# A change to a kernel

A Trainium2 kernel in raw Bass. Each change is traced through the code before it is run; then its result is given, and at the end why.

## The inputs

From the reference program:

~~~python
kernel_name = 'mk_audio_tower_d2_tok_audfeat256_r4_5712c7'
~~~

The reference program's inputs, by name, type and shape:

~~~text
x: float32 [16, 750, 64]
L0_tok_W_in: float32 [2, 64, 64]
L0_tok_b_in: float32 [2, 64]
L0_tok_W_out: float32 [2, 64, 64]
L0_tok_b_out: float32 [2, 64]
L0_tok_core_diag: float32 [64]
L0_tok_conv_filter: float32 [15]
L0_attn_W_Q: float32 [64, 64]
L0_attn_W_K: float32 [64, 64]
L0_attn_W_V: float32 [64, 64]
L0_ffn_Wq_pk: float32 [64, 512]
L0_ffn_pk_keys: float32 [2, 64, 8, 32]
L0_ffn_Wq: float32 [64, 512]
L0_ffn_keys_table: float32 [32768, 64]
L0_ffn_values_table: float32 [32768, 64]
L0_ffn_Wo: float32 [512, 64]
L1_attn_Wk: float32 [64, 64]
L1_attn_Wq: float32 [64, 64]
L1_attn_Wv: float32 [64, 64]
L1_attn_Wlr: float32 [64, 1]
L1_attn_blr: float32 [1]
L1_attn_Ws: float32 [2, 64, 64]
L1_attn_bs: float32 [2, 64]
L1_ffn_W1: float32 [64, 256]
L1_ffn_b1: float32 [256]
L1_ffn_Wg: float32 [256, 8]
L1_ffn_bg: float32 [8]
L1_ffn_Wd: float32 [8, 256, 64]
L1_ffn_bd: float32 [8, 64]
~~~

## The kernel

This version passes the check below. Parts that the changes do not touch are left out, as marked.

~~~python
from contextlib import ExitStack
import numpy as np
import concourse.bass as bass
from concourse import mybir
F32 = mybir.dt.float32
U32 = mybir.dt.uint32
U16 = mybir.dt.uint16
BF16 = mybir.dt.bfloat16
ALU = mybir.AluOpType
ACT = mybir.ActivationFunctionType
AX_X = mybir.AxisListType.X
B, S_IN, D = 16, 750, 64
TAPS, STRIDE = 15, 2
PAD = TAPS // 2
S = (S_IN + 2 * PAD - TAPS) // STRIDE + 1
P = 125
NT = S // P
HALF = S_IN // 2
TWOS = (TAPS + 1) // 2
H, K, SUB = 8, 16, 64
NKV = SUB * SUB
RUNS = [(a, K // (a + 1)) for a in range(K // 2)]
TAIL_AT = sum(n for _, n in RUNS)
CAND = TAIL_AT + K - K // 2
OFFS = [sum(n for _, n in RUNS[:i]) for i in range(len(RUNS))]
STARTS = OFFS + [TAIL_AT + i for i in range(K - K // 2)]
LATE = 3
CHUNKS = NKV // 128
STEPS = H * CHUNKS
SPREAD_LAG, SUM_LAG, RING = 2, 6, 6
SLOTS = STEPS + SUM_LAG
FACTORS = 4
PREPARED_EVERY, LATER_FROM = 2, 30
PIECE = 8
PIECES = STEPS // PIECE
PIECE_RING = 4
I1S = 32
GROUPS = SUB // I1S
TAG = 256
# ... lines 40 to 45 stand in the diff
FILL_FIRST = (4, 12, 30)
FILL_SECOND = (18, 14, 30)
FILL_VO, FILL_QUERY, FIRST_HEAD = (2, 2, 2), 2, 4
STEPS_A = (5, 5, 5, 5, 5, 5, 5, 4)
STEPS_B = (5, 5, 5, 5, 5, 5, 4, 3)
NEXT_FROM = 6
LATE_PIECES = 4
FILL_LAST = (1, 2)
PICKS_INSIDE = (3, 3, 3, 3, 3, 2, 0, 0)
OWN = sum(FILL_VO) + FILL_QUERY + FIRST_HEAD + sum(STEPS_A[:NEXT_FROM]) + sum(STEPS_B[:NEXT_FROM])
EARLY = sum(STEPS_A[NEXT_FROM:]) + sum(STEPS_B[NEXT_FROM:]) + sum(FILL_LAST)
AHEAD = sum(FILL_PREPARE) + sum(FILL_GRADIENT) + sum(FILL_FIRST) + sum(FILL_SECOND)
assert EARLY + AHEAD + OWN == SLOTS, (EARLY, AHEAD, OWN, SLOTS)
assert EARLY + AHEAD - SUM_LAG >= (H - LATE) * CHUNKS
# ... lines 60 to 76 stand in the diff
            j -= LATER_FROM - FACTORS * PREPARED_EVERY
        elif j >= FACTORS * PREPARED_EVERY:
            return None
        n, odd = divmod(j, PREPARED_EVERY)
        n += FACTORS
        return divmod(n, FACTORS) if odd == 0 and n < H * FACTORS else None
ORDER = Schedule()
HID, E = 256, 8
PAIR = 2
PAIR_STEPS = PAIR * NT // 2
EPS = 1e-5
LOWEST = -3.0e38
LR, WD, GEPS = 1e-3, 1e-2, 1e-8
ALR_SCALE = 0.1 * 2.0 / D
class Alone:
    def __init__(self, engine, passed):
        self.engine, self.passed = engine, passed
    def wait_ge(self, semaphore, value):
        self.engine.wait_ge(semaphore, value)
        if not isinstance(value, int):
            self.engine.sem_inc(self.passed, 1)
def tower(nc, xT, w_tok, b_tok, core, taps, w_rope, w_v, pk_q, pk_keys, w_q, kv_table,
          w_o, m_k, m_q, m_v, m_lr, m_blr, m_params, m_b, m_w1T, f_w1, f_b1, f_wg, f_bg, f_wd,
          f_bd, c_rope, c_decay, c_mask, c_ident, c_iota, c_runs, c_keys, c_hot, c_spread, out):
    with ExitStack() as ctx:
        def sb(name, shape, dt=F32):
            return ctx.enter_context(nc.sbuf_tensor(name, shape, dt))
        def bank(name, n=1):
            return ctx.enter_context(nc.psum_tensor(name, [128, n, 512], F32))
        def sem(name):
            return ctx.enter_context(nc.semaphore(name))
        ident = sb("ident", [128, 128])
# ... lines 109 to 171 left out
        rest = front[0:P, 0:2 * H * SUB].rearrange("p (g k) -> p g k", k=SUB)
        cand = sb("cand", [P, H, CAND])
        crest = front[0:P, 2 * H * SUB:2 * H * SUB + H * CAND].rearrange("p (h c) -> p h c", c=CAND)
        f16 = sb("f16", [P, H, K])
        pos = sb("pos", [P, H, K], U32)
        picks = sb("picks", [P, 2 * SUB * K])
# ... lines 178 to 181 left out
        ex = sb("ex", [P, 2 * H, SUB])
        store = sb("store", [128, 18508])
        held = [0]
        def hold(parts, n):
            at = held[0]
            held[0] += n
            assert held[0] <= 18508
            return store[0:parts, at:held[0]]
        table = hold(128, PIECE_RING * PIECE * 2 * D).rearrange("p (r c d) -> p r c d", r=PIECE_RING, c=PIECE)
        first_of = hold(128, H * S).rearrange("p (h s) -> p h s", h=H)
        second_of = hold(128, GROUPS * H * S // 2).bitcast(BF16).rearrange("p (g h s) -> p g h s", g=GROUPS, h=H)
        ranksT = hold(128, H * S // 2).bitcast(BF16).rearrange("p (h s) -> p h s", h=H)
        ranks = hold(P, NT * H * SUB).bitcast(BF16).rearrange("p (t h k) -> p t h k", t=NT, h=H)
# ... lines 195 to 207 stand in the diff
        n2T_now = halves[0:D, S:2 * S]
        vo = shared[0:P, 4 * S:].rearrange("p (j d) -> p j d", j=NT)
        oT = two_q[D:128, 0:S]
        prob_odd = sb("prob_odd", [P, 2, S])
# ... lines 212 to 235 left out
        mi8 = sb("mi8", [P, PAIR * NT, 8], U32)
        mif = sb("mif", [P, PAIR * NT])
        c8 = sb("c8", [P, PAIR * NT, E])
        pkq_s = store[0:D // 2, 6144:7168].rearrange("p (g d) -> p g d", d=D)
        pkk_s = store[0:D // 2, 7168:8192].rearrange("p (g d) -> p g d", d=SUB)
        hot_s = store[:, 0:CHUNKS * 128]
        spread_s = store[:, CHUNKS * 128:CHUNKS * 128 + CHUNKS // GROUPS * 128]
        work = bank("work", 2)
# ... lines 244 to 250 stand in the diff
            frec ediff part_step wgt_done kept vo_mm vo_done q_mm
            q_done s_mm s_masked s_max s_exp s_rec s_norm pT_mm pT_done half_mm half_done turned_mm o_mm h2_done h2_kept queries_sent
            mq_done x0_mm x0_done alr_done z_mm sig_done silu_a x_done dd_a d_done err_a g2_done dz2_done
# ... lines 254 to 260 stand in the diff
        piece_in = [sem(f"piece_in{r}") for r in range(PIECE_RING)]
        first_loads = [(wtok_s, w_tok), (bias_s, b_tok), (core_s[:, 0:1], core), (ident, c_ident), (taps_s, taps)]
        loads = [(pkq_s, pk_q), (pkk_s, pk_keys), (wrope_s, w_rope), (wv_s, w_v), (halves[D:128], c_rope.rearrange("d k j s -> d (k j s)")), (decay, c_decay), (mask, c_mask), (iota, c_iota),
                 (runs, c_runs), (keys_f, c_keys),
# ... lines 265 to 274 left out
        def tile(t):
            return slice(t * P, (t + 1) * P)
        flat = store[:]
        used = [0]
        def tail(parts, *shape):
            at = used[0]
            used[0] += int(np.prod(shape))
            assert used[0] <= 18508
# ... lines 283 to 311 left out
        def _(sp):
# ... lines 313 to 315 left out
            def keep(b):
# ... lines 317 to 321 left out
                nc.sync.sem_inc(s["saved"], 1)
            load_x(0)
            for dst, src in first_loads[0::2]:
                nc.sync.dma_start(dst[:], src).then_inc(s["loaded_first"], 16)
            for dst, src in loads:
                nc.sync.dma_start(dst[:], src).then_inc(s["loaded"], 16)
            nc.sync.dma_start(hot_s, c_hot).then_inc(s["hot_in"], 16)
            nc.sync.dma_start(spread_s, c_spread).then_inc(s["hot_in"], 16)
            nc.sync.sem_inc(s["saved"], 1)
            nc.sync.sem_inc(s["sent"], 1)
# ... lines 332 to 359 left out
            def send(p):
# ... lines 361 to 365 left out
                nc.sync.sem_inc(s["sent"], 1)
# ... lines 367 to 370 left out
            nc.sync.sem_inc(s["t_x"], 2)
            nc.sync.sem_inc(s["t_h3"], 1)
# ... lines 373 to 380 left out
        def _(pool):
            pool = Alone(nc.gpsimd, s["pool_waits"])
            nc.gpsimd.memset(mixed[:], 0.0)
            nc.gpsimd.memset(x0[:], 1.0)
            nc.gpsimd.memset(x1[:], 1.0)
            nc.gpsimd.memset(eps[:], EPS)
            nc.gpsimd.memset(grads[:], 0.0)
            nc.gpsimd.memset(edge[:], 1.0 - K)
# ... lines 389 to 395 stand in the diff
                nc.gpsimd.wait_ge(s["begun"], b + 1)
                nc.gpsimd.sem_inc(s["pool_waits"], 1)
                for i in range(STEPS):
                    weigh(i)
        @block.tensor
        def _(pe):
            pe = Alone(nc.tensor, s["pe_waits"])
            mm, tr = nc.tensor.matmul, nc.tensor.transpose
            def turned(dst, done, of=nrm):
                for t in range(NT):
                    last = tr(dst[0:D, tile(t)], of[:, t, :], ident[0:P, 0:P])
                last.then_inc(done, 1)
            slot = [0]
            def fill(b, n):
# ... lines 410 to 423 stand in the diff
                    elif k == 1:
                        last = mm(to[:, tile(t)], firsts[:, t, h].rearrange("p a i -> p (a i)"), ident[0:P, 0:P], start=True, stop=True)
# ... lines 426 to 442 stand in the diff
                if 0 <= i < STEPS:
                    h, c = i // CHUNKS, i % CHUNKS
                    n = i // PIECE
                    if i % PIECE == 0:
                        pe.wait_ge(piece_in[n % PIECE_RING], 16 * (n // PIECE_RING + 1))
                    if c == 0 and h >= 1:
                        pe.wait_ge(s["acc_done"], b * H + h)
                    pe.wait_ge(s["weighed"], i + 1)
                    last = mm(accu[:, 0, 0:S], table[:, n % PIECE_RING, i % PIECE, :], dense_w[:, i % RING, :],
                              start=(c == 0), stop=(c == CHUNKS - 1))
# ... lines 453 to 461 stand in the diff
                    last = mm(sims[0:D, ph // H, (ph % H) * SUB:(ph % H + 1) * SUB], pkq_s[:, ph, :], pkk_s[:, ph, :],
                              start=True, stop=True)
                last.then_inc(s["fold_mm"], 1)
                pe.wait_ge(s["fold_done"], 1)
            def prepare(b, fills=()):
# ... lines 467 to 470 left out
                for n, rhs in enumerate((x_in[:], tok[:, 0], tok[:, 1])):
# ... lines 472 to 475 left out
                    mm(work[:, 0, 0:HALF], wtok_s[:, n], rhs, start=True, stop=True).then_inc(s["tok_mm"], 1)
                    between()
                pe.wait_ge(s["tok_act"], b * 4 + 3)
                for c in range(2):
                    half = slice(c * D, (c + 1) * D)
                    last = mm(work[:, c, 0:HALF], wtok_s[half, 3], tok[half, 0], start=True, stop=True)
# ... lines 482 to 521 left out
            def similarities(b, t):
                if t == 0:
                    pe.wait_ge(s["nT_done"], b * 2 + 2)
                else:
                    pe.wait_ge(s["sim_kept"], b * NT + t)
                    pe.wait_ge(s["pick_step"], (b * NT + (t - 1)) * PICK_STEPS + 3)
# ... lines 528 to 531 left out
            def attention(b, following):
# ... lines 533 to 548 left out
                def queries(h):
                    mm(work[0:D, 0, 0:S], wq_s[:, h], halves[:, S:2 * S], start=True, stop=True).then_inc(s["q_mm"], 1)
                def scores(h):
# ... lines 552 to 554 left out
                    for i, dst in enumerate((sims[0:P, 0, 0:P], sims[0:P, 0, P:S], sims[0:P, 1, 0:S])):
                        last = mm(dst, qT[:, h % 2, tile(i)], kvT[:, h, 0:(i + 1) * P], start=True, stop=True)
                    last.then_inc(s["s_mm"], 1)
                def mix(h):
                    pe.wait_ge(s["pT_done"], b * H + h + 1)
                    for j in range(NT):
                        last = mm(work[D:128, 0, j * P:S], vo[:, j, h * D:(h + 1) * D], pT[:, min(j, 1), (0, 0, 2 * P)[j]:(S, 2 * P, S)[j]],
                                  start=(h == 0 and j == 0), stop=(h == H - 1 and j == NT - 1), skip_group_check=True)
# ... lines 563 to 565 left out
                if following:
                    pe.wait_ge(s["sim_kept"], b * NT + 2 * NT)
# ... lines 568 to 570 left out
                for h in range(H):
                    if h + 1 >= H - LATE and h + 1 < H:
                        pe.wait_ge(s["acc_done"], b * H + h + 2)
                    if h == NEXT_FROM and following:
                        count_anew()
                        begin(b + 1)
                    if h + 1 < H:
                        scores(h + 1)
# ... lines 579 to 586 stand in the diff
                    if h >= 1:
                        mix(h - 1)
                    if h + 1 >= H - LATE and h + 1 < H:
                        outputs(h + 1)
                        pe.wait_ge(s["vo_done"], b * (NT + LATE) + NT + h + 2 - (H - LATE))
                    pe.wait_ge(s["s_norm"], b * H + h + 1)
                    for c, (half, at) in enumerate(BLOCKS):
                        if c == 3:
                            if h < NEXT_FROM:
                                fill(b, STEPS_B[h])
                            elif following:
                                fill(b + 1, STEPS_B[h])
                            pe.wait_ge(s["half_done"], b * (H + 1) + h + 1)
                        last = tr(work[0:P, 1, c % 3 * P:(c % 3 + 1) * P], prob[h % 2][:, half, at:at + P], ident[0:P, 0:P])
# ... lines 601 to 613 left out
            def gradient(b, following):
# ... lines 615 to 624 left out
                mm(work[D:128, 0, 0:S], mlrb[:], n3T[:], start=True, stop=True).then_inc(s["x0_mm"], 1)
                between()
                pe.wait_ge(s["x0_done"], b + 1)
                mm(work[0:D, 0, 0:S], params[0:D, 0, :], x0[0:D, :], start=True, stop=True).then_inc(s["z_mm"], 1)
# ... lines 629 to 631 left out
                mm(sims[0:D, 1, 0:S], params[0:D, 1, :], x1[0:D, :], start=True, stop=True).then_inc(s["z_mm"], 1)
                between()
                pe.wait_ge(s["dz2_done"], b + 1)
                mm(work[D:128, 1, 0:S], w1T_s[:], dz[:, 1, :], start=True, stop=True).then_inc(s["dx_mm"], 1)
                between()
                pe.wait_ge(s["dz_done"], b + 1)
                for l in range(2):
                    for t in range(NT):
                        dst = (work[0:P, 0], sims[0:P, 1])[l]
                        tr(dst[:, t * D:(t + 1) * D], (x0, x1)[l][0:D, tile(t)], ident[0:D, 0:D])
                        last = tr(dst[:, 192 + t * D:192 + (t + 1) * D], dz[:, l, tile(t)], ident[0:D, 0:D])
# ... lines 643 to 645 left out
                for l in range(2):
                    for t in range(NT):
                        last = mm(work[0:D + 1, 1, l * D:(l + 1) * D], xt[:, l, t, :], dzt[:, l, t, :],
                                  start=(t == 0), stop=(t == NT - 1))
# ... lines 650 to 656 stand in the diff
                    nc.tensor.sem_inc(piece_in[r], -(16 * PIECES // PIECE_RING))
            def begin(b):
                nc.tensor.sem_inc(s["begun"], 1)
                pe.wait_ge(s["wgt_done"], b * NT + NT)
                for k in range(FACTORS):
                    factor(b, 0, k)
            def ahead(b, behind):
                prepare(b, FILL_PREPARE)
                similarities(b, 0)
                if behind:
                    pe.wait_ge(s["sim_kept"], b * NT + 1)
                    gradient(b - 2, True)
                else:
                    fill(b - 1, sum(FILL_GRADIENT))
                fill(b - 1, FILL_FIRST[0])
                similarities(b, 1)
                fill(b - 1, sum(FILL_FIRST[1:]) + FILL_SECOND[0])
                similarities(b, 2)
                fill(b - 1, sum(FILL_SECOND[1:]))
            def retrieve(p, chosen):
# ... lines 677 to 679 left out
                for c in range(PAIR):
                    last = mm(sims[0:D, c, 0:S], upd[:, 2, 0:D], x0_p[:, c, :], start=True, stop=True)
# ... lines 682 to 685 left out
                for c in range(PAIR):
                    last = mm(sims[0:D, c, 0:S], upd[:, 2, D:2 * D], x1_p[:, c, :], start=True, stop=True)
# ... lines 688 to 702 left out
                for half, dst in ((1, sims), (0, work)):
                    for c in range(PAIR):
                        last = mm(dst[:, c, 0:S], fw1_s[:, half * 128:(half + 1) * 128], nT_p[:, c, :], start=True, stop=True)
                    last.then_inc(s["h_mm"], 1)
            def logits(p):
                pe.wait_ge(s["h_act"], p * 2 + 2)
                for n in range(PAIR * NT):
                    dst = accu[0:P, 0, n * E:(n + 1) * E]
                    for c in range(HID // 128):
                        last = mm(dst, hid[:, c, n // NT, tile(n % NT)], fwg_s[:, c, :], start=(c == 0), stop=(c == HID // 128 - 1))
                last.then_inc(s["lg_mm"], 1)
            def experts(p, k):
                pe.wait_ge(s["y_bias"], p * PAIR_STEPS + (k + 1))
                for n in range(2 * k, 2 * k + 2):
                    dst = dense[0:P, n % 2, :]
                    for c in range(HID // 128):
                        last = mm(dst, hid[:, c, n // NT, tile(n % NT)], fwd_s[:, c, :], start=(c == 0), stop=(c == HID // 128 - 1))
# ... lines 720 to 722 left out
            nc.tensor.sem_inc(s["piece_out"], PIECE_RING)
            nc.tensor.sem_inc(s["g_done"], 1)
            nc.tensor.sem_inc(s["h2_done"], 1)
            prepare(0)
            for t in range(NT):
# ... lines 728 to 734 stand in the diff
                attention(b, True)
                ahead(b + 2, True)
            attention(B - 2, True)
            fill(B - 1, sum(FILL_PREPARE))
            gradient(B - 2, True)
            fill(B - 1, sum(FILL_FIRST) + sum(FILL_SECOND))
            attention(B - 1, False)
            gradient(B - 1, False)
            nc.tensor.sem_inc(s["y_bias"], 1)
# ... lines 744 to 752 left out
        def _(act):
            act = Alone(nc.scalar, s["act_waits"])
            fn = nc.scalar.activation
            tables_used = {}
            def table_for(function):
                column = tables_used.setdefault(function, len(tables_used))
                fn(spare[:, column:column + 1], eps[0:1, 0:1], function)
            def deviation(n, var_ready, std_done, to=std, of=mv):
                act.wait_ge(var_ready, n)
                fn(to[:], of[:, :, 1], ACT.Sqrt, bias=eps[:, 0:1]).then_inc(std_done, 1)
            def keep(b):
# ... lines 764 to 767 left out
                nc.scalar.copy(h1_now[:], h1[:])
                nc.scalar.copy(n2T_now, n2T[0:D]).then_inc(s["kept"], 1)
            slot = [0]
            def fill(b, n):
                for j in range(slot[0], slot[0] + n):
                    dense_slot(b, j)
# ... lines 774 to 801 stand in the diff
                    act.wait_ge(s["piece_out"], b * PIECES + PIECE_RING + (h + 1) * (CHUNKS // PIECE))
                    nc.scalar.copy(kvT[:, h, :], accu[:, 0, 0:S]).then_inc(s["acc_done"], 1)
            def prepare(b, fills=(), behind=False):
                fills = iter(fills)
# ... lines 806 to 812 left out
                for n, dst in enumerate((0, 1, 0)):
                    act.wait_ge(s["tok_mm"], b * 4 + n + 1)
                    fn(tok[:, dst], work[:, 0, 0:HALF], ACT.Tanh, bias=bias_s[:, n:n + 1]).then_inc(s["tok_act"], 1)
# ... lines 816 to 819 left out
                fn(mixed[0:D, PAD:PAD + S_IN].rearrange("d (c t) -> d c t", c=2), work[0:D, :, 0:HALF], ACT.Tanh,
                   bias=bias_s[0:D, 3:4])
                fn(mixed[D:128, PAD - 1:PAD - 1 + S_IN].rearrange("d (c t) -> d c t", c=2), work[D:128, :, 0:HALF], ACT.Tanh,
                   bias=bias_s[D:128, 3:4]).then_inc(s["tok_act"], 1)
# ... lines 824 to 826 left out
                nc.scalar.copy(nT, work[0:D, 1, 0:S]).then_inc(s["nT_done"], 1)
# ... lines 828 to 830 left out
                nc.scalar.copy(v_s[:].rearrange("p t d -> p (t d)"), sims[0:P, 1, 0:NT * D]).then_inc(s["v_done"], 1)
# ... lines 832 to 835 left out
                nc.scalar.copy(n2T[D:128], work[0:D, 1, 0:S]).then_inc(s["nT_done"], 1)
            def keep_similarities(b, t):
                act.wait_ge(s["sim_mm"], b * NT + t + 1)
                nc.scalar.copy(rest.rearrange("p g k -> p (g k)"), sims[0:P].rearrange("p c k -> p (c k)")).then_inc(s["sim_kept"], 1)
            def soften(b, t):
# ... lines 841 to 844 left out
                fn(wgt[:], wgt[:], ACT.Exp).then_inc(s["fexp"], 1)
            def attention(b, soften_next=None):
                for j in range(NT):
                    act.wait_ge(s["vo_mm"], b * (NT + LATE) + j + 1)
                    nc.scalar.copy(vo[:, j, 0:(H - LATE) * D], work[0:P, 0, 0:(H - LATE) * D]).then_inc(s["vo_done"], 1)
# ... lines 850 to 863 left out
                for h in range(H):
# ... lines 865 to 877 left out
                    if h + 1 >= H - LATE and h + 1 < H:
                        act.wait_ge(s["vo_mm"], b * (NT + LATE) + NT + h + 2 - (H - LATE))
                        nc.scalar.copy(vo[:, :, (h + 1) * D:(h + 2) * D], work[0:P, 1, 0:NT * D].rearrange("p (j d) -> p j d", d=D)).then_inc(s["vo_done"], 1)
                    act.wait_ge(s["half_mm"], b * H + h + 1)
                    nc.scalar.copy(pT[:, 0, :], work[0:P, 1, 0:S]).then_inc(s["half_done"], 1)
# ... lines 883 to 887 left out
                    nc.scalar.copy(pT[:, 1, :], work[0:P, 1, 0:S]).then_inc(s["pT_done"], 1)
                act.wait_ge(s["turned_mm"], b + 1)
                nc.scalar.copy(oT, work[D:128, 0, 0:S]).then_inc(s["half_done"], 1)
# ... lines 891 to 893 left out
            def gradient(b, following, behind=False):
# ... lines 895 to 901 left out
                nc.scalar.copy(n3T[:], sims[0:D, 1, 0:S]).then_inc(s["nTm_done"], 1)
                between()
                act.wait_ge(s["x0_mm"], b + 1)
                nc.scalar.copy(x0[0:D, :], work[0:D, 0, 0:S]).then_inc(s["x0_done"], 1)
                between()
                fn(sg[:, 2, :], work[D:128, 0, 0:S], ACT.Sigmoid, bias=mblr_s[D:128, 0:1]).then_inc(s["alr_done"], 1)
                nc.scalar.copy(n3T[:], sims[0:D, 1, 0:S]).then_inc(s["mq_done"], 1)
                for l, z in enumerate((work[0:D, 0, 0:S], sims[0:D, 1, 0:S])):
                    act.wait_ge(s["z_mm"], b * 2 + l + 1)
                    fn(sg[:, l, :], z, ACT.Sigmoid, bias=mb_s[:, l:l + 1]).then_inc(s["sig_done"], 1)
# ... lines 912 to 914 left out
                for l, src in enumerate((work[0:P, 0], sims[0:P, 1])):
                    nc.scalar.copy(xt[:, l, :, 0:D], src[:, 0:192].rearrange("p (t d) -> p t d", d=D))
                    last = nc.scalar.copy(dzt[:, l, :, :], src[:, 192:384].rearrange("p (t d) -> p t d", d=D))
                last.then_inc(s["t_done"], 1)
# ... lines 919 to 925 stand in the diff
                    keep_factor(b, 0, k)
            def ahead(b, behind):
                prepare(b, FILL_PREPARE, behind)
                keep_similarities(b, 0)
                if behind:
                    gradient(b - 2, True, True)
                else:
                    fill(b - 1, sum(FILL_GRADIENT))
# ... lines 934 to 942 left out
            def retrieve(p, chosen):
                for l in range(2):
                    act.wait_ge(s["t_z"], p * 2 + (l + 1))
                    fn(sg_p, sims[0:D, :, 0:S], ACT.Sigmoid).then_inc(s["t_sig"], 1)
# ... lines 947 to 951 left out
                fn(std_p, mv_p[:, :, 1], ACT.Sqrt, bias=eps[:, 0:1]).then_inc(s["t_std"], 1)
                act.wait_ge(s["t_turn"], p + 1)
                nc.scalar.copy(nT_p, sims[0:D, :, 0:S]).then_inc(s["t_nT"], 1)
                table_for(ACT.Gelu)
                for n, (half, src) in enumerate(((1, sims), (0, work))):
                    act.wait_ge(s["h_mm"], p * 2 + (n + 1))
                    fn(hid[:, half], src[:, :, 0:S], ACT.Gelu, bias=fb1_s[:, half:half + 1]).then_inc(s["h_act"], 1)
                table_for(ACT.Sigmoid)
            def exp_logits(p):
                table_for(ACT.Exp)
                act.wait_ge(s["lg_d"], p + 1)
                fn(e8[:], e8[:], ACT.Exp).then_inc(s["lg_exp"], 1)
            for dst, src in first_loads[1::2]:
                nc.scalar.dma_start(dst[:], src).then_inc(s["loaded_first"], 16)
# ... lines 966 to 976 left out
            nc.scalar.copy(hot[:].rearrange("p c d -> p (c d)"), hot_s).then_inc(s["hot_done"], 1)
# ... lines 978 to 994 left out
        def _(dve):
# ... lines 996 to 1022 left out
            def normalise_kept(b):
# ... lines 1024 to 1026 left out
                for t in range(NT):
                    last = v.tensor_scalar(nrm_m[:, t, :], h2[:, t, :], mv_m[:, t, 0:1], rstd_m[:, t:t + 1],
                                           ALU.subtract, ALU.mult)
                last.then_inc(s["ml_n"], 1)
            def prepare(b, picking=iter(()), behind=False):
# ... lines 1032 to 1034 left out
                v.scalar_tensor_tensor(tok[:, 1], tok[:, 1], core_s[:, 0:1], tok[:, 1], ALU.mult, ALU.mult).then_inc(s["tok_sq"], 1)
# ... lines 1036 to 1040 left out
                dve.wait_ge(s["h0_done"], b + 1)
                normalise(h0, b * 2 + 1, s["ln_stats"], s["ln_var"], s["ln_std"], s["ln_inv"], s["ln_n"])
                if isinstance(b, int) and b == 0:
                    dve.wait_ge(s["loaded"], ALL_LOADED)
# ... lines 1045 to 1051 stand in the diff
                    v.memset(wq_s[D:128], 0.0)
                    v.tensor_copy(simw[0:D], sims[0:D, 0])
                    v.tensor_copy(simw[D:128], sims[0:D, 1]).then_inc(s["fold_done"], 1)
                dve.wait_ge(s["qk_mm"], b + 1)
                v.tensor_tensor(qk, work[0:D, :, 0:S], rope_t[:, 0], ALU.mult).then_inc(s["rope_a"], 1)
                v.tensor_tensor(qk_b, sims[0:D, :, 0:S], rope_t[:, 1], ALU.mult).then_inc(s["rope_b"], 1)
# ... lines 1058 to 1063 left out
                for j, src in enumerate((work[0:P, 0], work[0:P, 1], sims[0:P, 0])):
                    last = v.tensor_tensor(ret[:, j, 0:S - j * P], src[:, 0:S - j * P], decay[:, 0:S - j * P], ALU.mult)
# ... lines 1066 to 1073 left out
            def pick_rows(b, t):
                n = b * NT + t + 1
                def at_step(k):
                    dve.wait_ge(s["pick_step"], b * (NT * PICK_STEPS) + (t * PICK_STEPS + k))
                dve.wait_ge(s["sim_kept"], n)
                for g in range(2 * H):
                    last = v.max(s16[:, g, 0:8], rest[:, g, :])
                last.then_inc(s["pick_step"], 1)
                at_step(1)
                yield
                v.tensor_tensor(ex[:], rest, s16[:, :, 0:1].broadcast_to([P, 2 * H, SUB]), ALU.subtract).then_inc(s["ediff"], 1)
# ... lines 1085 to 1096 left out
                last.then_inc(s["pick_step"], 1)
# ... lines 1098 to 1101 left out
                last.then_inc(s["pick_step"], 1)
# ... lines 1103 to 1107 left out
                v.tensor_tensor(cand[:, :, TAIL_AT:], s16[:, 0:H, K // 2:K],
                                s16[:, H:, 0:1].broadcast_to([P, H, K // 2]), ALU.add).then_inc(s["pick_step"], 1)
# ... lines 1110 to 1112 left out
                last.then_inc(s["pick_step"], 1)
# ... lines 1114 to 1118 left out
                last.then_inc(s["pick_step"], 1)
# ... lines 1120 to 1123 left out
                last.then_inc(s["pick_step"], 1)
# ... lines 1125 to 1130 left out
                last.then_inc(s["pick_step"], 1)
                at_step(8)
                v.tensor_tensor(over_k, pos[:].unsqueeze(2).broadcast_to([P, H, K, K]),
                                runs[:].unsqueeze(3).broadcast_to([P, H, K, K]), ALU.is_ge).then_inc(s["pick_step"], 1)
                yield
                at_step(9)
                v.tensor_reduce(over[:, :, 0:K], over_k, AX_X, ALU.add).then_inc(s["pick_step"], 1)
                yield
                at_step(10)
                v.scalar_tensor_tensor(less[:], over[:, :, 1:], float(K), over[:, :, 0:K], ALU.add,
                                       ALU.subtract).then_inc(s["pick_step"], 1)
                v.scalar_tensor_tensor(codes[:, :, 1], i16[:, H:], float(TAG),
                                       iota[:].unsqueeze(1).broadcast_to([P, H, K]), ALU.mult, ALU.add).then_inc(s["pick_step"], 1)
                at_step(11)
                v.scalar_tensor_tensor(codes[:, :, 0], i16[:, 0:H], float(TAG), less[:], ALU.mult,
                                       ALU.add).then_inc(s["pick_step"], 1)
                if t == 0 and not (isinstance(b, int) and b == 0):
                    dve.wait_ge(s["factors_out"], b)
                at_step(13)
                yield
                def ranks_of(h):
                    k = 14 + 3 * (h // 2)
                    v.tensor_tensor(hit, codes[:, h:h + 2].unsqueeze(3).broadcast_to([P, 2, 2, SUB, K]),
                                    keys[:].unsqueeze(1).unsqueeze(1).broadcast_to([P, 2, 2, SUB, K]),
                                    ALU.bitwise_xor).then_inc(s["pick_step"], 1)
                    at_step(k)
                    yield
                    v.tensor_tensor(hit[:, :, :, :, 0:K // 2], hit[:, :, :, :, 0:K // 2], hit[:, :, :, :, K // 2:],
                                    ALU.min).then_inc(s["pick_step"], 1)
                    at_step(k + 1)
                    v.tensor_reduce(ranks[:, t, h:h + 2, :].rearrange("p h (a i) -> p h a i", a=2), hit[:, :, :, :, 0:K // 2], AX_X,
                                    ALU.min).then_inc(s["pick_step"], 1)
# ... lines 1163 to 1174 left out
                v.tensor_tensor(left, left, esum[:, 1, :].unsqueeze(2).broadcast_to([P, H, SUB]),
                                ALU.mult).then_inc(s["part_step"], 1)
                parts(1)
                yield
                v.tensor_copy(seconds[:, t, :, :, 0], halves_of).then_inc(s["part_step"], 1)
                parts(2)
                v.tensor_tensor(halves_of, halves_of, seconds[:, t, :, :, 0], ALU.subtract).then_inc(s["part_step"], 1)
                parts(3)
                yield
                v.tensor_copy(seconds[:, t, :, :, 1], halves_of).then_inc(s["part_step"], 1)
                parts(4)
                v.tensor_tensor(seconds[:, t, :, :, 2], halves_of, seconds[:, t, :, :, 1], ALU.subtract).then_inc(s["wgt_done"], 1)
# ... lines 1187 to 1192 left out
            def attention(b, picking=iter(())):
                def softmax_max(h):
                    n = b * H + h + 1
                    dve.wait_ge(s["s_mm"], n)
                    v.tensor_tensor(prob[h % 2], sims[0:P, :, 0:S], mask[:], ALU.add).then_inc(s["s_masked"], 1)
# ... lines 1198 to 1219 left out
            def gradient(b, following, picking=iter(()), behind=False):
# ... lines 1221 to 1227 left out
                for l, (z, xin, xout) in enumerate(((work[0:D, 0, 0:S], x0[0:D], x1[0:D]), (sims[0:D, 1, 0:S], x1[0:D], x2[:]))):
# ... lines 1229 to 1232 left out
                    v.scalar_tensor_tensor(s_a[:, l, :], z, mb_s[:, l:l + 1], sg[:, l, :], ALU.add,
                                           ALU.mult).then_inc(s["silu_a"], 1)
# ... lines 1235 to 1237 left out
                    v.scalar_tensor_tensor(d_a[:, l, :], s_a[:, l, :], 1.0, sg[:, l, :], ALU.subtract,
                                           ALU.mult).then_inc(s["dd_a"], 1)
# ... lines 1240 to 1245 left out
                v.scalar_tensor_tensor(g2, x2[:], ALR_SCALE, sg[:, 2, :], ALU.mult, ALU.mult).then_inc(s["g2_done"], 1)
                dve.wait_ge(s["g2_done"], b + 1)
                dve.wait_ge(s["d_done"], b * 2 + 2)
                v.tensor_tensor(dz[:, 1, :], g2, d_a[:, 1, :], ALU.mult).then_inc(s["dz2_done"], 1)
# ... lines 1250 to 1253 left out
                v.tensor_tensor(dz[:, 0, :], g2, d_a[:, 0, :], ALU.mult).then_inc(s["dz_done"], 1)
# ... lines 1255 to 1267 left out
            def retrieve(p, chosen):
                for l, (xin, xout) in enumerate(((x0_p[0:D], x1_p[0:D]), (x1_p[0:D], x2_p))):
                    n = p * 2 + (l + 1)
                    dve.wait_ge(s["t_sig"], n)
                    v.tensor_tensor(silu_p, sims[0:D, :, 0:S], sg_p, ALU.mult).then_inc(s["t_silu"], 1)
# ... lines 1273 to 1303 left out
            def exponents(p):
# ... lines 1305 to 1308 left out
                v.tensor_tensor(lg, accu[0:P, 0, 0:PAIR * NT * E].rearrange("p (t e) -> p t e", e=E),
                                fbg_s[:].unsqueeze(1).broadcast_to([P, PAIR * NT, E]), ALU.add).then_inc(s["choice_step"], 1)
                dve.wait_ge(s["choice_step"], p * 10 + 1)
                v.tensor_reduce(lmax[:, 0, :], lg, AX_X, ALU.max).then_inc(s["choice_step"], 1)
                dve.wait_ge(s["choice_step"], p * 10 + 2)
                v.tensor_tensor(e8[:], lg, lmax[:, 0, :].unsqueeze(2).broadcast_to([P, PAIR * NT, E]),
                                ALU.subtract).then_inc(s["lg_d"], 1)
            def choose(p):
                n = p + 1
                dve.wait_ge(s["lg_exp"], n)
                v.tensor_reduce(lmax[:, 1, :], e8[:], AX_X, ALU.add).then_inc(s["choice_step"], 1)
                dve.wait_ge(s["choice_step"], p * 10 + 3)
                v.reciprocal(lmax[:, 2, :], lmax[:, 1, :]).then_inc(s["choice_step"], 1)
                dve.wait_ge(s["choice_step"], p * 10 + 4)
                v.tensor_tensor(p8[:], e8[:], lmax[:, 2, :].unsqueeze(2).broadcast_to([P, PAIR * NT, E]),
                                ALU.mult).then_inc(s["choice_step"], 1)
                dve.wait_ge(s["choice_step"], p * 10 + 5)
                for t in range(PAIR * NT):
                    last = v.max(m8[:, t, :], p8[:, t, :])
                last.then_inc(s["choice_step"], 1)
                dve.wait_ge(s["choice_step"], p * 10 + 6)
                for t in range(PAIR * NT):
                    last = v.max_index(mi8[:, t, :], m8[:, t, :], p8[:, t, :])
                last.then_inc(s["choice_step"], 1)
                dve.wait_ge(s["choice_step"], p * 10 + 7)
                v.tensor_copy(mif[:], mi8[:, :, 0]).then_inc(s["choice_step"], 1)
                dve.wait_ge(s["choice_step"], p * 10 + 8)
                v.tensor_tensor(c8[:], iota[:, 0:E].unsqueeze(1).broadcast_to([P, PAIR * NT, E]),
                                mif[:].unsqueeze(2).broadcast_to([P, PAIR * NT, E]), ALU.is_equal).then_inc(s["choice_step"], 1)
                dve.wait_ge(s["choice_step"], p * 10 + 9)
                v.tensor_tensor(c8[:], c8[:], p8[:], ALU.mult).then_inc(s["choice_step"], 1)
                dve.wait_ge(s["choice_step"], p * 10 + 10)
                dve.wait_ge(s["t_res"], n)
            def apply_choice(p, k):
# ... lines 1343 to 1349 left out
                v.tensor_tensor(wy, wy, c8[:, two, :].unsqueeze(3).broadcast_to([P, 2, E, D]), ALU.mult).then_inc(s["wy"], 1)
# ... lines 1351 to 1356 left out
            v.tensor_scalar(core_s[:, 1:2], core_s[:, 0:1], -1.0, None, ALU.mult).then_inc(s["upd_step"], 1)
            dve.wait_ge(s["upd_step"], 1)
# ... lines 1359 to 1384 left out
            v.tensor_scalar(upd[:, 0, :], grads[:], -1.0, None, ALU.mult).then_inc(s["upd_step"], 1)
            dve.wait_ge(s["upd_step"], 2)
            v.tensor_tensor(upd[:, 0, :], upd[:, 0, :], grads[:], ALU.max).then_inc(s["upd_step"], 1)
            dve.wait_ge(s["upd_step"], 3)
            v.tensor_scalar(upd[:, 0, :], upd[:, 0, :], GEPS, None, ALU.add).then_inc(s["upd_step"], 1)
            dve.wait_ge(s["upd_step"], 4)
            v.reciprocal(upd[:, 1, :], upd[:, 0, :]).then_inc(s["upd_step"], 1)
            dve.wait_ge(s["upd_step"], 5)
            v.scalar_tensor_tensor(upd[:, 1, :], upd[:, 1, :], LR, grads[:], ALU.mult, ALU.mult).then_inc(s["upd_step"], 1)
            dve.wait_ge(s["upd_step"], 6)
            v.scalar_tensor_tensor(upd[:, 2, :], params[:].rearrange("p l d -> p (l d)"), 1.0 - LR * WD, upd[:, 1, :],
                                   ALU.mult, ALU.subtract).then_inc(s["upd_done"], 1)
# ... lines 1397 to 1404 left out
def tables():
    f = np.float32
    inv = f(1.0) / f(10000.0) ** (np.arange(0, D, 2, dtype=f) / f(D))
    pos = np.arange(S, dtype=f)
    ang = (pos[:, None] * inv[None, :]).astype(f)
    base = (np.arange(0, D, 2, dtype=f) + f(0.4 * D)) / f(1.4 * D)
    scale = base[None, :] ** (pos[:, None] / f(512.0))
    rope = np.zeros((D, 2, 2, S), f)
    for n, by in enumerate((scale, f(1.0) / scale)):
        c, sn = (np.cos(ang) * by).T, (np.sin(ang) * by).T
        rope[:, 0, n] = np.concatenate([c, c])
        rope[:, 1, n] = np.concatenate([-sn, sn])
    ahead = np.arange(S)[None, :] - np.arange(P)[:, None]
    decay = np.where(ahead >= 0, f(0.96875) ** np.maximum(ahead, 0).astype(f), f(0)).astype(f)
    hidden = np.where(np.arange(P)[None, :] > np.arange(P)[:, None], f(LOWEST), f(0))
    mask = np.zeros((P, 2, S), f)
    mask[:, 0, 0:P] = hidden
    mask[:, 0, 2 * P:] = hidden
    mask[:, 1, 2 * P:] = hidden
    iota = np.tile(np.arange(K, dtype=f), (P, 1))
    runs = np.tile(np.array(STARTS, f), (P, H, 1))
    keys = np.tile(np.arange(SUB, dtype=f) * f(TAG), (P, 1))
# ... lines 1427 to 1433 stand in the diff
    from concourse.bass_utils import run_bass_kernel_spmd as run
    a = {k: np.ascontiguousarray(v) for k, v in inputs.items()}
    wq, wk = a["L0_attn_W_Q"], a["L0_attn_W_K"]
    even_odd = lambda w: np.concatenate([w[:, 0::2], w[:, 1::2]], 1)
    odd_even = lambda w: np.concatenate([w[:, 1::2], w[:, 0::2]], 1)
    w_in, w_out = a["L0_tok_W_in"], a["L0_tok_W_out"]
    zero = np.zeros((D, D), np.float32)
    both = lambda w: np.block([[w, zero], [zero, w]])
    biases = np.stack([a["L0_tok_b_in"][0], a["L0_tok_b_in"][1], a["L0_tok_b_out"][1], a["L0_tok_b_out"][0]], 1)
    taps = np.append(a["L0_tok_conv_filter"].reshape(-1), np.float32(0)).astype(np.float32)
    feeds = [
        a["x"].transpose(0, 2, 1).reshape(B, D, 2, HALF).transpose(0, 2, 1, 3).reshape(B, 2 * D, HALF),
        np.stack([both(w_in[0]), both(w_in[1]), both(w_out[1]), np.tile(w_out[0], (2, 2))], 1),
        np.tile(biases, (2, 1)), np.tile(a["L0_tok_core_diag"].reshape(D, 1), (2, 1)),
        np.concatenate([np.tile(taps[0::2], (D, 1)), np.tile(taps[1::2], (D, 1))]),
        np.stack([even_odd(wq), even_odd(wk), odd_even(wq), odd_even(wk)], 1), a["L0_attn_W_V"],
        a["L0_ffn_Wq_pk"].reshape(D, 2 * H, D // 2).transpose(2, 1, 0),
        a["L0_ffn_pk_keys"].transpose(3, 0, 2, 1).reshape(D // 2, 2 * H, SUB),
        a["L0_ffn_Wq"],
        np.concatenate([a["L0_ffn_keys_table"], a["L0_ffn_values_table"]], 1).reshape(PIECES, PIECE, 128, 2 * D).transpose(0, 2, 1, 3).reshape(PIECES, 128, PIECE * 2 * D),
# ... lines 1454 to 1463 left out
    for n, x in enumerate(feeds):
        arrays[f"in_{n}"] = np.ascontiguousarray(x)
        args.append(nc.dram_tensor(f"in_{n}", x.shape, F32, kind="ExternalInput").ap())
    args.append(nc.dram_tensor("out", (B, S, D), F32, kind="ExternalOutput").ap())
    tower(nc, *args)
    return run(nc, [arrays], core_ids=[0]).results[0]["out"]
~~~

## The check

Each version is built for the chip and then run in the instruction-level simulator with its race detector on. The run must end, and the outputs must be finite and agree with the reference within bounds. A version can fail by a data race, a semaphore race, a deadlock, NaN or inf, wrong values, a read of memory that it has not written, or a refusal by the build. The simulator fills memory that was never written with NaN and refuses most reads of bytes that still belong to an earlier tile.

## Change 1, to the kernel above

~~~diff
--- before.py
+++ after.py
@@ -40,6 +40,7 @@
 PIECES_SOON = 17
 PICK_STEPS = 13 + 3 * (H // 2)
 FAR = 1024.0
+BANKS = 3
 FILL_PREPARE = (2, 2, 2, 3, 6, 4, 4, 4, 6)
 FILL_GRADIENT = (2, 4, 4, 7, 4, 4, 5)
 PICKS_GRADIENT = (1, 1, 1, 1, 1, 1, 1)
@@ -60,17 +61,17 @@
 assert sum(PICKS_INSIDE) == PIECES_SOON
 class Schedule:
     def __init__(self):
-        self.spread, self.factor = {}, {}
+        self.step, self.factor = {}, {}
         items = [("factor", (0, k)) for k in range(FACTORS)]
         for j in range(SLOTS):
-            if 0 <= j - SPREAD_LAG < STEPS:
-                items.append(("spread", j - SPREAD_LAG))
             if self.factor_at(j) is not None:
                 items.append(("factor", self.factor_at(j)))
+            if j < STEPS:
+                items.append(("step", j))
         for n, (kind, what) in enumerate(items):
-            (self.spread if kind == "spread" else self.factor)[what] = n
-        self.items = len(items)
-        assert self.items % 2 == 0
+            (self.step if kind == "step" else self.factor)[what] = n
+        self.items = items
+        assert len(items) % BANKS == 0
     @staticmethod
     def factor_at(j):
         if j >= LATER_FROM:
@@ -195,13 +196,11 @@
         firsts = hold(P, NT * H * 2 * SUB).rearrange("p (t h a i) -> p t h a i", t=NT, h=H, a=2)
         seconds = hold(P, NT * H * 3 * SUB // 2).bitcast(BF16).rearrange("p (t h g j i) -> p t h g j i", t=NT, h=H, g=GROUPS, j=3)
         hot = sb("hot", [128, CHUNKS, 128], BF16)
-        far = sb("far", [128, 128], BF16)
         edge = sb("edge", [128, 1])
         ident_b = sb("ident_b", [P, P], BF16)
         spread = sb("spread", [128, CHUNKS // GROUPS, 128], BF16)
         over = sb("over", [P, H, K + 1])
         less = sb("less", [P, H, K])
-        past = sb("past", [128, 2, S], BF16)
         dense_w = sb("dense_w", [128, RING, S])
         kvT = sb("kvT", [128, H, S])
         h1_now = sb("h1_now", [P, NT, D])
@@ -244,7 +243,6 @@
         sims = bank("sims", 2)
         accu = bank("accu")
         dense = bank("dense", 3)
-        coded = dense[:, 2, 0:S]
         names = """loaded_first loaded fold_mm fold_done prep tapd x_in tok_mm tok_act tok_sq conv h0_done ln_stats
             ln_var ln_std ln_inv ln_n nT_mm nT_done ml_stats ml_var ml_std ml_inv ml_n nTm_mm nTm_done qk_mm
             v_done rope_a rope_b rope_done ret_mm ret_done mix_mm h1_done sim_mm sim_kept sim_read fdiff fexp fsum
@@ -254,7 +252,7 @@
             dx_mm g1_done dz_done t_mm t_done g_mm g_done upd_done out_ready out_sent t_h2 t_x0 t_z t_sig
             t_silu t_x t_tr t_h3 t_stats t_var t_std t_inv t_norm t_turn t_bias t_nT t_res t_ones saved sent
             h_mm h_act y_mm lg_mm lg_d y_bias lg_exp wy wy_sum pe_waits act_waits dve_waits sp_waits
-            pool_waits pick_step upd_step choice_step coded past spread taken begun factors_out weighed
+            pool_waits pick_step upd_step choice_step coded past spread taken factored factor_kept begun factors_out weighed
             acc_done piece_out hot_in hot_done""".split()
         assert len(names) == len(set(names))
         s = {n: sem(n) for n in names}
@@ -389,7 +387,7 @@
             nc.gpsimd.memset(over[:], 0.0)
             nc.gpsimd.memset(xt[:], 1.0).then_inc(s["prep"], 1)
             def weigh(i):
-                pool.wait_ge(s["taken"], ORDER.spread[i] + 1)
+                pool.wait_ge(s["taken"], i + 1)
                 nc.gpsimd.tensor_tensor(dense_w[:, i % RING, :], dense_w[:, i % RING, :], first_of[:, i // CHUNKS, :],
                                         ALU.mult).then_inc(s["weighed"], 1)
             for b in range(0, B):
@@ -410,14 +408,18 @@
                 for j in range(slot[0], slot[0] + n):
                     dense_slot(b, j)
                 slot[0] = (slot[0] + n) % SLOTS
-            def bank_free(n):
-                if n >= 2:
-                    pe.wait_ge(s["taken"], n - 1)
-                return dense[:, n % 2]
+            def bank_free(b, n):
+                if n >= BANKS:
+                    kind, what = ORDER.items[n - BANKS]
+                    if kind == "step":
+                        pe.wait_ge(s["taken"], what + 1)
+                    else:
+                        pe.wait_ge(s["factor_kept"], (b * H + what[0]) * FACTORS + what[1] + 1)
+                return dense[:, n % BANKS]
             def factor(b, h, k):
                 if h >= 2 and h % 2 == 0 and k == 0:
                     pe.wait_ge(s["pick_step"], (b * NT + (NT - 1)) * PICK_STEPS + 13 + 3 * (h // 2 + 1))
-                to = bank_free(ORDER.factor[h, k])
+                to = bank_free(b, ORDER.factor[h, k])
                 for t in range(NT):
                     if k == 0:
                         last = mm(to[:, tile(t)], ranks[:, t, h, :], ident_b[:], start=True, stop=True)
@@ -426,17 +428,15 @@
                     else:
                         last = mm(to[0:3 * I1S, tile(t)], seconds[:, t, h, k - 2].rearrange("p j i -> p (j i)"), ident_b[:],
                                   start=True, stop=True)
-                last.then_inc(s["spread"], 1)
+                last.then_inc(s["factored"], 1)
             def dense_slot(b, j):
                 i = j - SPREAD_LAG
                 if 0 <= i < STEPS:
                     h, c = i // CHUNKS, i % CHUNKS
-                    to = bank_free(ORDER.spread[i])
-                    if j > STEPS:
-                        pe.wait_ge(s["past"], i + 1)
-                    mm(to[:, 0:S], spread[0:3 * I1S, c % (CHUNKS // GROUPS), :], second_of[0:3 * I1S, c // (CHUNKS // GROUPS), h, :],
-                       start=True, stop=False)
-                    mm(to[:, 0:S], far[:], past[:, i % 2, :], start=False, stop=True).then_inc(s["spread"], 1)
+                    pe.wait_ge(s["past"], i + 1)
+                    mm(dense[:, ORDER.step[i] % BANKS, 0:S], spread[0:3 * I1S, c % (CHUNKS // GROUPS), :],
+                       second_of[0:3 * I1S, c // (CHUNKS // GROUPS), h, :],
+                       start=False, stop=True, skip_group_check=True).then_inc(s["spread"], 1)
                 if ORDER.factor_at(j) is not None:
                     factor(b, *ORDER.factor_at(j))
                 i = j - SUM_LAG
@@ -453,9 +453,11 @@
                     if i % PIECE == PIECE - 1:
                         last.then_inc(s["piece_out"], 1)
                 if j < STEPS:
-                    if j >= 1:
-                        pe.wait_ge(s["past"], j)
-                    mm(coded, hot[:, j % CHUNKS, :], ranksT[:, j // CHUNKS, :], start=True, stop=True).then_inc(s["coded"], 1)
+                    if j % CHUNKS == 0:
+                        pe.wait_ge(s["factor_kept"], (b * H + j // CHUNKS + 1) * FACTORS)
+                    to = bank_free(b, ORDER.step[j])
+                    mm(to[:, 0:S], hot[:, j % CHUNKS, :], ranksT[:, j // CHUNKS, :], start=True, stop=True,
+                       skip_group_check=True).then_inc(s["coded"], 1)
             def fold():
                 pe.wait_ge(s["loaded"], ALL_LOADED)
                 for ph in range(2 * H):
@@ -579,8 +581,6 @@
                     if h < NEXT_FROM:
                         fill(b, STEPS_A[h])
                     elif following:
-                        if h == NEXT_FROM:
-                            pe.wait_ge(s["taken"], FACTORS)
                         fill(b + 1, STEPS_A[h])
                     if h + 2 < H:
                         queries(h + 2)
@@ -650,7 +650,7 @@
                 last.then_inc(s["g_mm"], 1)
                 between()
             def count_anew():
-                nc.tensor.sem_inc(s["taken"], -ORDER.items)
+                nc.tensor.sem_inc(s["taken"], -STEPS)
                 nc.tensor.sem_inc(s["past"], -STEPS)
                 nc.tensor.sem_inc(s["weighed"], -STEPS)
                 for r in range(PIECE_RING):
@@ -728,7 +728,6 @@
                 similarities(0, t)
             pe.wait_ge(s["hot_done"], 1)
             begin(0)
-            pe.wait_ge(s["taken"], FACTORS)
             fill(0, EARLY)
             ahead(1, False)
             for b in range(0, B - 2):
@@ -774,28 +773,28 @@
                 slot[0] = (slot[0] + n) % SLOTS
             def keep_factor(b, h, k):
                 n = ORDER.factor[h, k]
-                act.wait_ge(s["spread"], n + 1)
-                src = dense[:, n % 2, 0:S]
+                act.wait_ge(s["factored"], (b * H + h) * FACTORS + k + 1)
+                src = dense[:, n % BANKS, 0:S]
                 if k == 0:
                     last = fn(ranksT[:, h, :], src, ACT.Identity, bias=edge[:, 0:1])
                 elif k == 1:
                     last = nc.scalar.copy(first_of[:, h, :], src)
                 else:
                     last = nc.scalar.copy(second_of[0:3 * I1S, k - 2, h, :], src[0:3 * I1S])
-                last.then_inc(s["taken"], 1)
+                last.then_inc(s["factor_kept"], 1)
                 if (h, k) == (H - 1, FACTORS - 1):
                     nc.scalar.sem_inc(s["factors_out"], 1)
             def dense_slot(b, j):
                 i = j - SPREAD_LAG
                 if 0 <= i < STEPS:
-                    n = ORDER.spread[i]
-                    act.wait_ge(s["spread"], n + 1)
-                    fn(dense_w[:, i % RING, :], dense[:, n % 2, 0:S], ACT.Relu).then_inc(s["taken"], 1)
+                    act.wait_ge(s["spread"], i + 1)
+                    fn(dense_w[:, i % RING, :], dense[:, ORDER.step[i] % BANKS, 0:S], ACT.Relu, scale=-1.0).then_inc(s["taken"], 1)
                 if ORDER.factor_at(j) is not None:
                     keep_factor(b, *ORDER.factor_at(j))
                 if j < STEPS:
                     act.wait_ge(s["coded"], j + 1)
-                    fn(past[:, j % 2, :], coded, ACT.Relu).then_inc(s["past"], 1)
+                    here = dense[:, ORDER.step[j] % BANKS, 0:S]
+                    fn(here, here, ACT.Relu, scale=FAR).then_inc(s["past"], 1)
                 i = j - SUM_LAG
                 if i >= 0 and i % CHUNKS == CHUNKS - 1:
                     h = i // CHUNKS
@@ -919,7 +918,7 @@
                 between()
                 between()
             def count_anew():
-                nc.scalar.sem_inc(s["spread"], -ORDER.items)
+                nc.scalar.sem_inc(s["spread"], -STEPS)
                 nc.scalar.sem_inc(s["coded"], -STEPS)
             def begin(b):
                 for k in range(FACTORS):
@@ -1045,7 +1044,6 @@
                     v.tensor_copy(mlrb[:], mlr_s[:].broadcast_to([D, D]))
                     dve.wait_ge(s["fold_mm"], 1)
                     v.tensor_copy(keys[:], keys_f[:].unsqueeze(2).broadcast_to([P, SUB, K]))
-                    v.tensor_scalar(far[:], ident[:], -FAR, None, ALU.mult)
                     v.tensor_copy(ident_b[:], ident[0:P, 0:P])
                     v.memset(edge[SUB:128], 0.0)
                     v.memset(qT[D:128], 0.0)
@@ -1427,7 +1425,7 @@
     row, key, chunk = np.arange(128)[:, None, None], np.arange(128)[None, None, :], np.arange(CHUNKS)[None, :, None]
     hot = np.where(row < SUB, row == key % SUB, row - SUB == 2 * chunk + key // SUB).astype(f).reshape(128, CHUNKS * 128)
     row, key, chunk = np.arange(128)[:, None, None], np.arange(128)[None, None, :], np.arange(CHUNKS // GROUPS)[None, :, None]
-    spread = np.where(row < 3 * I1S, row % I1S == 2 * chunk + key // SUB, False).astype(f).reshape(128, CHUNKS // GROUPS * 128)
+    spread = -np.where(row < 3 * I1S, row % I1S == 2 * chunk + key // SUB, False).astype(f).reshape(128, CHUNKS // GROUPS * 128)
     return [rope, decay, mask, np.eye(128, dtype=f), iota, runs, keys, hot, spread]
 def kernel(**inputs):
     import concourse.bacc as bacc
~~~

### Trace

1. Hunks in order.
 - `BANKS = 3` is added.
 - `Schedule` numbers factors and steps as one item list, factor before step in a slot, and asserts a multiple of 3.
 - SBUF tiles `far` and `past` and the alias `coded` go.
 - Semaphores `factored` and `factor_kept` come in.
 - Pool's `weigh` waits `taken >= i + 1`.
 - `bank_free(b, n)` waits for item n-3 and is called for factors and for the coded matmul.
 - The spread matmul accumulates into the step's own bank with `start=False`.
 - Two waits `taken >= FACTORS` go, and the resets become `-STEPS`.
 - ACT writes `Relu(FAR*x)` in place in PSUM and later `Relu(-x)` into `dense_w`.
 - The `spread` table is negated.

2. Constants. S = 749 // 2 + 1 = 375, so 375 fp32 are 1500 bytes, within a 2 KiB bank. CHUNKS = 32, STEPS = 256, SLOTS = 262. `factor_at` gives n = 4..7 at slots 0, 2, 4, 6; from slot 30 it subtracts 22, so slots 30, 32, ..., 76 give n = 8..31. Items are 4 + 28 + 256 = 288 = 3 * 96, and the assert holds. The next batch's item 0 therefore falls on the bank after item 287's.

3. Item order at the start. Items 0..3 are the factors of head 0. Slot 0: factor (1,0) is item 4, step 0 is item 5. Slot 1: step 1 is item 6. Slot 2: factor (1,1) is item 7, step 2 is item 8, in the bank of item 5, which is step 0. Can step 2 be coded? PE slot 2 first issues the spread of step 0, which waits `past >= 1` from ACT slot 0. ACT slot 2 first takes step 0, then keeps the factor. The wait `taken >= 1` is met before ACT needs `coded >= 3`, so there is no cycle here.

4. Middle and late slots. Factor 30 at item n has steps 28 and 29 at n-2 and n-1. Step 30 waits for step 28, taken in ACT slot 30; step 31 waits for step 29, taken in ACT slot 31. Factor 32 waits for factor 30. From slot 79 on a step waits for step j-3, taken in ACT slot j-1. At slots 256 and 257 only the spreads of steps 254 and 255 remain, waiting `past >= 255` and `past >= 256`, which ACT issued in slots 254 and 255.

5. Could a PE fill end in a slot needing ACT's same slot while ACT stands before that fill? In slots 0-7 and 30-77 the coded matmul now needs ACT's take of the same slot; previously it needed ACT slot j-1. A lone-slot fill there would be exposed. Printed PE fills are 5, 4, 4, 3, then `FILL_LAST = (1, 2)` at slots 16 and 17-18, outside those ranges. `FILL_PREPARE` covers 19..51 and `FILL_GRADIENT` 52..81, none smaller than 2. The old dependence on ACT slot j-1 already required ACT to have entered such a fill. Some ACT fill calls in attention are left out; the printed ones use the same sums. No cycle is visible.

6. Does the accumulation really add onto ACT's value? The coded matmul has `start=True` over 128 partitions and columns 0:375, which clears the bank's bits and sets those columns. ACT then writes the same columns. The Trainium skill's PSUM page says ScalarE writes neither set nor clear the bits, and that a following matmul without the clearing flag accumulates onto engine-written data where the bit is set. The spread matmul covers the same 128 partitions and columns. No other matmul can enter the bank between, since within the batch any later user is item n+3, which waits `taken`, and the next batch's items come after all spreads in PE's own order. The group is opened and closed by the coded matmul, and both carry `skip_group_check=True`. The add lands.

7. Arithmetic. Old: Relu(x - 1024*Relu(c)). New: the bank holds 1024*Relu(c) - x after the negated table, and `scale=-1.0` gives Relu(x - 1024*Relu(c)). In `-np.where(...).astype(f).reshape(...)` the minus applies to the finished float array; -1 is exact in bf16. With c <= 0 the seed is zero, so the three bf16 parts sum as before. The penalty is now fp32 rather than a bf16 `past`, so no less exact.

8. Operand legality. ACT reads and writes PSUM at fp32, allowed. Scales are immediates. The spread matmul still contracts 96 rows in bf16 on both sides. In-place ACT reads and writes the same elements.

9. Bank conflicts. Per step: PE coded, ACT after `coded`, PE after `past >= i + 1`, ACT after `spread >= i + 1`, next owner after `taken` or `factor_kept`. Every handover has its own increment on the producing instruction. Items 0, 1, 2 have no wait; their banks last held steps 253, 254, 255. PE issued the sum of step 255 only after `weighed >= 256`, and Pool weighed after `taken >= 256`, so ACT's reads were over. That sum is slot 261, within `OWN`, before `h == NEXT_FROM`.

10. Removed waits `taken >= FACTORS`. They guarded `ranksT`, `second_of` and `first_of` of head 0. The new wait at `j % CHUNKS == 0`, `factor_kept >= (b*H + h + 1)*FACTORS`, covers all four factors of each head. Head 2 starts at slot 64, its factors lie in slots 30..36; head 7 starts at 224, factors 70..76. Pool's read of `first_of` follows through coded, spread and `taken`.

11. Counters. `factored` and `factor_kept` run on to 16 * 32 = 512 without resets, with one producer each, in item order; `keep_factor` waits the matching `(b*H + h)*FACTORS + k + 1`. `taken`, `past`, `spread`, `coded` each gain exactly 256 per batch, matching `-STEPS`. Could PE raise `coded` for the next batch before ACT's reset? Coded 0 waits for `factor_kept`, raised in ACT's `begin`; that call site is left out, but the printed order of definitions puts the reset with the new batch. `taken` and `past` are reset by PE after its last wait at 256, and ACT raises them only after new coded work. Pool resumes on `begun`, raised after the reset.

12. `dense_w` ring of 6. ACT writes slot i after spread i, issued in PE slot i+2; the sum of step i-6 was issued in slot i. Matmuls complete in order, so the reuse is ordered. SBUF use shrinks with `far` and `past` gone. `experts` uses `dense` banks 0 and 1 only in the tail, after the last sums.

13. Weighing. The riskiest new access is the spread matmul accumulating onto a ScalarE-written bank; it is closed by the coded matmul's `start=True` over the same region and by `pe.wait_ge(s["past"], i + 1)`. The residual doubt lies in left-out ACT call sites. The forecast is a pass.

Verdict before the run: it passes the check (chance of passing: 87 in 100).

### Result

The version passed the check. It also gave the right result on a Trainium2 chip.

## Why change 1 passed

A near version failed with a data race:

~~~text
PsumBankConflict: PSUM bank conflict (core 0): Activation READ(banks) and the earlier PE WRITE(banks) both use PSUM bank 5, partitions 0-31, and nothing orders them: the earlier instruction is PE instruction #91 and engine Activation is only synchronized with PE instructions through #90.
Prior Instruction I-9686 :  PE Matmult wait:S[factor_kept]>=4 out=[dt.float32@banks_set+2560:[[4096, 128], [1, 375]]] in=[dt.bfloat16@store_set+20192:[[37016, 128], [1, 375]], dt.bfloat16@hot_set:[[4096, 128], [1, 128]]] start_tensor_calc=True stop_tensor_calc=True tile_size=(128, 128) tile_position=(0, 0)  update:S[coded]++1
[cut]
~~~

From that version to this one (the hunks that bear on the fault; 5 others are left out):

~~~diff
--- before.py
+++ after.py
@@ -59,12 +60,27 @@
 assert EARLY + AHEAD - SUM_LAG >= (H - LATE) * CHUNKS
 assert sum(PICKS_INSIDE) == PIECES_SOON
-def factor_at(j):
-    if j >= LATER_FROM:
-        j -= LATER_FROM - FACTORS * PREPARED_EVERY
-    elif j >= FACTORS * PREPARED_EVERY:
-        return None
-    n, odd = divmod(j, PREPARED_EVERY)
-    n += FACTORS
-    return divmod(n, FACTORS) if odd == 0 and n < H * FACTORS else None
+class Schedule:
+    def __init__(self):
+        self.step, self.factor = {}, {}
+        items = [("factor", (0, k)) for k in range(FACTORS)]
+        for j in range(SLOTS):
+            if self.factor_at(j) is not None:
+                items.append(("factor", self.factor_at(j)))
+            if j < STEPS:
+                items.append(("step", j))
+        for n, (kind, what) in enumerate(items):
+            (self.step if kind == "step" else self.factor)[what] = n
+        self.items = items
+        assert len(items) % BANKS == 0
+    @staticmethod
+    def factor_at(j):
+        if j >= LATER_FROM:
+            j -= LATER_FROM - FACTORS * PREPARED_EVERY
+        elif j >= FACTORS * PREPARED_EVERY:
+            return None
+        n, odd = divmod(j, PREPARED_EVERY)
+        n += FACTORS
+        return divmod(n, FACTORS) if odd == 0 and n < H * FACTORS else None
+ORDER = Schedule()
 HID, E = 256, 8
 PAIR = 2
@@ -224,11 +240,8 @@
         hot_s = store[:, 0:CHUNKS * 128]
         spread_s = store[:, CHUNKS * 128:CHUNKS * 128 + CHUNKS // GROUPS * 128]
-        banks = bank("banks", 8)
-        work = banks[:, 0:2]
-        sims = banks[:, 2:4]
-        accu = banks[:, 4:5]
-        coded = banks[:, 5, 0:S]
-        dense = banks[:, 6:8]
-        lent = banks[:, 1:6:2, S:S + P]
+        work = bank("work", 2)
+        sims = bank("sims", 2)
+        accu = bank("accu")
+        dense = bank("dense", 3)
         names = """loaded_first loaded fold_mm fold_done prep tapd x_in tok_mm tok_act tok_sq conv h0_done ln_stats
             ln_var ln_std ln_inv ln_n nT_mm nT_done ml_stats ml_var ml_std ml_inv ml_n nTm_mm nTm_done qk_mm
@@ -396,17 +409,23 @@
                     dense_slot(b, j)
                 slot[0] = (slot[0] + n) % SLOTS
+            def bank_free(b, n):
+                if n >= BANKS:
+                    kind, what = ORDER.items[n - BANKS]
+                    if kind == "step":
+                        pe.wait_ge(s["taken"], what + 1)
+                    else:
+                        pe.wait_ge(s["factor_kept"], (b * H + what[0]) * FACTORS + what[1] + 1)
+                return dense[:, n % BANKS]
             def factor(b, h, k):
                 if h >= 2 and h % 2 == 0 and k == 0:
                     pe.wait_ge(s["pick_step"], (b * NT + (NT - 1)) * PICK_STEPS + 13 + 3 * (h // 2 + 1))
-                n = (b * H + h) * FACTORS + k
-                if n >= 1:
-                    pe.wait_ge(s["factor_kept"], n)
+                to = bank_free(b, ORDER.factor[h, k])
                 for t in range(NT):
                     if k == 0:
-                        last = mm(lent[:, t], ranks[:, t, h, :], ident_b[:], start=True, stop=True)
+                        last = mm(to[:, tile(t)], ranks[:, t, h, :], ident_b[:], start=True, stop=True)
                     elif k == 1:
-                        last = mm(lent[:, t], firsts[:, t, h].rearrange("p a i -> p (a i)"), ident[0:P, 0:P], start=True, stop=True)
+                        last = mm(to[:, tile(t)], firsts[:, t, h].rearrange("p a i -> p (a i)"), ident[0:P, 0:P], start=True, stop=True)
                     else:
-                        last = mm(lent[0:3 * I1S, t], seconds[:, t, h, k - 2].rearrange("p j i -> p (j i)"), ident_b[:],
+                        last = mm(to[0:3 * I1S, tile(t)], seconds[:, t, h, k - 2].rearrange("p j i -> p (j i)"), ident_b[:],
                                   start=True, stop=True)
                 last.then_inc(s["factored"], 1)
@@ -436,9 +454,9 @@
                         last.then_inc(s["piece_out"], 1)
                 if j < STEPS:
-                    if j >= 1:
-                        pe.wait_ge(s["past"], j)
                     if j % CHUNKS == 0:
                         pe.wait_ge(s["factor_kept"], (b * H + j // CHUNKS + 1) * FACTORS)
-                    mm(coded, hot[:, j % CHUNKS, :], ranksT[:, j // CHUNKS, :], start=True, stop=True).then_inc(s["coded"], 1)
+                    to = bank_free(b, ORDER.step[j])
+                    mm(to[:, 0:S], hot[:, j % CHUNKS, :], ranksT[:, j // CHUNKS, :], start=True, stop=True,
+                       skip_group_check=True).then_inc(s["coded"], 1)
             def fold():
                 pe.wait_ge(s["loaded"], ALL_LOADED)
@@ -759,12 +773,13 @@
                 slot[0] = (slot[0] + n) % SLOTS
             def keep_factor(b, h, k):
+                n = ORDER.factor[h, k]
                 act.wait_ge(s["factored"], (b * H + h) * FACTORS + k + 1)
-                to = (ranksT[:, h, :], first_of[:, h, :], second_of[:, 0, h, :], second_of[:, 1, h, :])[k].rearrange("p (t s) -> p t s", t=NT)
+                src = dense[:, n % BANKS, 0:S]
                 if k == 0:
-                    last = fn(to, lent, ACT.Identity, bias=edge[:, 0:1])
+                    last = fn(ranksT[:, h, :], src, ACT.Identity, bias=edge[:, 0:1])
                 elif k == 1:
-                    last = nc.scalar.copy(to, lent)
+                    last = nc.scalar.copy(first_of[:, h, :], src)
                 else:
-                    last = nc.scalar.copy(to[0:3 * I1S], lent[0:3 * I1S])
+                    last = nc.scalar.copy(second_of[0:3 * I1S, k - 2, h, :], src[0:3 * I1S])
                 last.then_inc(s["factor_kept"], 1)
                 if (h, k) == (H - 1, FACTORS - 1):
~~~

The easiest break was ACT copying a factor out of a PSUM bank while PE, already past that factor, writes the next coded result into the same bank. `to = bank_free(b, ORDER.step[j])` prevents it. Factors and steps share one item numbering over three banks, and an item n of 3 or more enters only after item n-3 was drained (`taken` or `factor_kept`). In slot 0, factor (1,0) is item 4 in bank 1 and step 0 is item 5 in bank 2, so copy and matmul never meet.

The near version had `lent = banks[:, 1:6:2, S:S + P]`, which is banks 1, 3 and 5, beside `coded = banks[:, 5, 0:S]`. The columns are disjoint but the bank is the same. The message's PE matmul waits `factor_kept>=4` and increments `coded`, so it is step 0 of batch 0. That wait covers head 0's four copies only. The ACT read is likely the copy of (1,0), whose `factored` wait reaches PE #90 and not #91.

The deciding rule is on the Trainium skill's PSUM page: engines must be kept apart by bank and quadrant, not by address. The message agrees. The accumulation onto ACT's data also held: `start=True` on the coded matmul sets the bits of the columns that the spread matmul uses.

The trace in hindsight. The forecast was right. Step 9 decided it, with every bank handover tied to `taken` or `factor_kept`; step 3 had already put items 4 and 5 in order.

Step 4 is false in "only the spreads of steps 254 and 255 remain": slots 256 and 257 also issue the sums of steps 250 and 251.

Step 5 is false in "In slots 0-7": steps 0 and 1 are items 5 and 6 and wait for items 2 and 3, factors (0,2) and (0,3), through `factor_kept`. Of those eight slots only 2-7 need ACT's take of the same slot.

Step 11 is false for `taken` in "after its last wait at 256": PE's last wait on it is `taken >= 253`, for the bank of step 255. The wait at 256 is Pool's, and PE's reset is safe because PE has waited `weighed >= 256`.

Steps 5 and 11 rested on left-out ACT call sites and on unseen uses of `FILL_LAST`; the pass settles those doubts for the simulator. The chip run gave the right result as well.

To carry over. When PSUM scratch areas are moved or shared, list for each bank and quadrant every engine that reads or writes it, whatever the columns, and check that the next writer waits for an increment that shows the last reader done, directly or through another engine, not for an earlier item's.
